# A change to a kernel

A Trainium2 kernel in raw Bass. Each change is traced through the code before it is run; then its result is given, and at the end why.

## The inputs

The reference program's inputs, by name, type and shape:

~~~text
L0_attn_x: float32 [8, 512, 128]
L0_attn_w_qkv: float32 [128, 384]
L0_attn_w_out: float32 [128, 128]
L0_ffn_router_w: float32 [7, 128]
L0_ffn_w_gate: float32 [7, 128, 512]
L0_ffn_w_up: float32 [7, 128, 512]
L0_ffn_w_down: float32 [7, 512, 128]
L0_ffn_sw_gate: float32 [1, 128, 512]
L0_ffn_sw_up: float32 [1, 128, 512]
L0_ffn_sw_down: float32 [1, 512, 128]
L1_attn_W_qkv: float32 [384, 128]
L1_attn_W_out: float32 [128, 128]
L1_ffn_gate_W: float32 [128, 8]
L1_ffn_gate_b: float32 [8]
L1_ffn_W1: float32 [8, 128, 256]
L1_ffn_b1: float32 [8, 256]
L1_ffn_W2: float32 [8, 256, 128]
L1_ffn_b2: float32 [8, 128]
L1_ffn_ln_gamma: float32 [128]
L1_ffn_ln_beta: float32 [128]
~~~

## The kernel

This version passes the check below. Parts that the changes do not touch are left out, as marked.

~~~python
from contextlib import ExitStack
import concourse.bass as bass
from concourse import mybir
F32 = mybir.dt.float32
BF16 = mybir.dt.bfloat16
U32 = mybir.dt.uint32
I32 = mybir.dt.int32
ALU = mybir.AluOpType
ACT = mybir.ActivationFunctionType
AX = mybir.AxisListType
P = 128
D = 128
S = 512
B = 8
NT = S // P
H = 16
DH = D // H
HG = 4
NG = H // HG
# ... lines 20 to 26 stand in the diff
KC = 10
EPS = 1e-5
def attention(nc, X, const, w, scratch, causal, due=None):
    L = "c" if causal else "w"
    KINDS = 1 if causal else 3
    U = 8 if causal else 12
    R = U // HG
    SMU = HG * NT
    MROWS = KINDS * HG * SPLIT
    CUT = 2 if causal else 4
    AHEAD = SMU * (U - CUT) // U
    NE = 2 * HG
    VC = 0 if causal else KC
    with nc.cleanup_on_exit(), ExitStack() as ctx:
        def sb(name, shape, dt=F32):
            return ctx.enter_context(nc.sbuf_tensor(L + name, shape, dt))
        def sem(name):
            return nc.alloc_semaphore(name=L + name)
        QS = sb("qs", [P, H, S], BF16)
        KS = sb("ks", [P, H, S], BF16)
        ML = sb("ml", [SPLIT, 2, 2 * HG, S], BF16)
        E = sb("e", [P, NE, 2 * S])
        V = sb("v", [P, NT, H, 2 * VC + VW])
        VP = V if causal else sb("vp", [P, DIL, H, VW])
        VS = sb("vs", [P, 2, NT, D])
# ... lines 52 to 55 left out
        xnT = sb("xnT", [P, S])
        QK = sb("qk", [P, 2, S])
        QR = sb("qr", [P, 2, S])
        PT = sb("pt", [P, 2, SPLIT, S], BF16)
        TQ = sb("tq", [P, 2, S])
        M = sb("m", [P, HG, NT, NT * DIL])
        MD = sb("md", [P, HG, NT, NT * DIL])
        NM = sb("nm", [P, KINDS * HG, NT])
        NR = sb("nr", [P, KINDS * HG, NT])
        MT = sb("mt", [P, NT, MROWS], BF16)
        MR = sb("mr", [MROWS, S], BF16)
        OS = sb("os", [P, 2, S])
        JUNK = sb("junk", [P, 4, S], BF16) if causal else None
        RL = sb("rl", [P, NT, KINDS * HG, 1])
        PR = sb("pr", [P, NT, KINDS * HG, DH])
        ON = sb("on", [P, NT, D])
        OT = sb("ot", [P, S])
        ST = ctx.enter_context(nc.psum_tensor(L + "st", [P, 2, 2 * S], F32))
# ... lines 74 to 80 stand in the diff
        s_pow = sem("pow")
        s_pj = sem("pj")
        s_vs = sem("vs")
        s_rope = sem("rope")
        s_xt = sem("xt")
# ... lines 86 to 89 left out
        s_vc = sem("vc")
        s_sm = sem("sm")
        s_mx = sem("mx")
# ... lines 93 to 99 stand in the diff
        s_tri = sem("tri")
        s_pv = sem("pv")
        s_ev = sem("ev")
        s_no = sem("no")
# ... lines 104 to 110 stand in the diff
        if due:
            s_yg = [sem(f"yg{i}") for i in range(2)]
        sdram, mdram = scratch
        SLOTS = B * NG
        def slot(n):
# ... lines 116 to 118 left out
            early = [round(i * AHEAD / (U - CUT)) for i in range(U - CUT + 1)]
            at = {}
            def put(i, name, which, *args):
                if 0 <= which < (B if name in SEQ else SLOTS):
                    at.setdefault(i, []).append((name, which, *args))
            put(1, "pv", n - 1, R - 1)
            put(5, "pv", n, 0)
            if causal:
                put(2, "evac", n - 1)
                put(3, "sel", n - 1)
                put(CUT - 1, "maxima", n + 1)
                put(CUT + 1, "rows", n + 1)
                if g == 0:
                    if b == 0:
                        put(0, "norm_stats", 1)
# ... lines 134 to 172 left out
            else:
# ... lines 174 to 191 left out
                if g == 1:
                    put(0, "proj", b + 1, 1)
                    put(0, "parts_out", b + 1, 0)
                    put(1, "part1", b + 1, 1)
                    put(2, "left1", b + 1, 1)
                    put(8, "part2", b + 1, 1)
                    put(8, "left2", b + 1, 1)
                    put(7, "parts_out", b + 1, 1)
                    put(half, "vcopy", b, 3)
                if g == 2:
                    put(0, "stacks", b + 1, 0)
                    put(0, "stacks", b + 1, 1)
                    put(1, "values", b + 1, 0)
                    put(9, "values", b + 1, 1)
                if g == 3:
                    put(0, "stacks", b + 1, 2)
                    put(0, "vcopy", b + 1, 0)
                    put(0, "vcopy", b + 1, 1)
            ev = at.get(-1, [])
            for i in range(U):
                ev.append(("scores", n, i))
                if i < CUT and n + 1 < SLOTS:
                    ev += [("smax", n + 1, AHEAD + j) for j in range(late[i], late[i + 1])]
                if i >= CUT and n + 2 < SLOTS:
# ... lines 216 to 225 stand in the diff
                order += [("rot", 0, side), ("join", 0, side)]
            order += [("part1", 0, side), ("left1", 0, side), ("part2", 0, side), ("left2", 0, side), ("parts_out", 0, side)]
        order += [("stacks", 0, 0), ("stacks", 0, 1), ("stacks", 0, 2), ("values", 0, 0)]
        if not causal:
            order.append(("values", 0, 1))
        order += [("vcopy", 0, 0), ("vcopy", 0, 1)]
        if due:
            order.append(("early", 1))
        order += [("smax", 0, j) for j in range(SMU)]
        order += [("maxima", 0), ("rows", 0)]
        order += [("smax", 1, j) for j in range(AHEAD)]
        order.append(("ready", 0))
        for n in range(SLOTS):
# ... lines 239 to 244 stand in the diff
                "xT": lambda: (s_xt, n + 1),
                "proj": lambda: (s_rope, 4 * n + 2 * more[0] + 1) if causal else (s_pj, 2 * n + more[0] + 1),
                "rot": lambda: (s_rope, 4 * n + 2 * more[0] + 2),
                "values": lambda: (s_vs, NV * n + more[0] + 1),
                "rows": lambda: (s_mr, n + 1),
                "sel": lambda: (s_no, NNO * n + 2),
                "heads_T": lambda: (s_ot, n + 1),
                "out_proj": lambda: (s_res, n + 1),
            }[name]()
        def walk(eng, handlers):
            turn = -1
            for e in order:
# ... lines 257 to 265 stand in the diff
        def window(x, t):
            n = P // DIL
            return x.rearrange("p (f i) -> p f i", f=DIL)[:, :, t * n:(t + 1) * n]
# ... lines 269 to 275 left out
        def _(pe):
            def xT(b, turn):
                pe.wait_ge(s_ln, 2 * b + 2)
                for t in range(NT):
                    m = pe.transpose(MI[:, t * P:(t + 1) * P], xn[:, t, :], const["ident"])
# ... lines 281 to 295 stand in the diff
                if j == 0:
                    pe.wait_ge(s_rd[g], 32 * b + 32)
                if n or j >= 2:
                    pe.wait_ge(s_mx, SMU * n + j - 1)
                keys = (t + 1) * P if causal else S
                pe.matmul(SM[:, j % 2, 0:keys], QS[0:MR0, h, t * P:(t + 1) * P], KS[0:MR0, h, 0:keys], start=True,
                          stop=True, skip_group_check=True).then_inc(s_sm, 1)
            def rows(n, g, b, turn):
                pe.wait_ge(s_ms, 4 * n + 4)
                out = MI[0:MROWS, 0:S // 2].bitcast(BF16)
                for t in range(NT):
                    m = pe.transpose(out[:, t * P:(t + 1) * P], MT[:, t, :], const["ident_b"])
                m.then_inc(s_full, 1)
            def scores(n, g, b, turn, i):
# ... lines 310 to 312 left out
                if i == 0:
                    pe.wait_ge(s_ml, 16 * MRD * (n + 1))
                if n or i >= 2:
                    pe.wait_ge(s_ex, U * n + i - 1)
# ... lines 317 to 323 stand in the diff
                        at = kind * S
                        pe.matmul(st[:, at:at + S], const["ones_b"][0:SPLIT, :], ML[:, g % 2, kind * HG + hs, :],
                                  start=True, stop=False, skip_group_check=True)
                        for t in range(NT):
                            q, k, out = QS[0:MR0, h, :], KS[0:MR0, h, :], st[:, at:at + S]
                            if kind == 0:
                                q, k, out = window(q, t), k[:, t * P:(t + 1) * P], window(out, t)
                            else:
                                q, k, out = q[:, t * P:(t + 1) * P], k[:, t::DIL], out[:, t * P:(t + 1) * P]
                            m = pe.matmul(out, k, q, start=False, stop=(t == NT - 1), skip_group_check=True)
# ... lines 334 to 340 stand in the diff
                pe.wait_ge(s_tri if causal else s_ex, U * n + HG * (r + 1))
                if r == 0:
                    pe.wait_ge(s_vc, n + 1)
                    if n:
                        pe.wait_ge(s_ev, n)
                if not causal and r == 0:
                    for kind in range(2):
                        for t in range(NT):
                            for hs in range(HG):
                                out = OA[VW * hs:VW * (hs + 1), :]
                                e = E[:, e_slot(g, hs), kind * S:(kind + 1) * S]
                                if kind == 0:
                                    out, e = window(out, t), window(e, t)
                                    val = V[:, t, g * HG + hs, 2 * VC:2 * VC + VW]
                                else:
                                    out, e = out[:, t * P:(t + 1) * P], e[:, t * P:(t + 1) * P]
                                    val = VP[:, t, g * HG + hs, :]
                                m = pe.matmul(out, val, e, start=(kind == 0 and t == 0), stop=False,
                                              skip_group_check=True)
                else:
                    blocks = cols(r) if causal else [(2 * (r - 1) + c, c * S, S) for c in range(2)]
                    for kb, at, width in blocks:
                        for hs in range(HG):
                            m = pe.matmul(OA[VW * hs:VW * (hs + 1), S - width:S], V[:, kb, g * HG + hs, 0:VW],
                                          E[:, e_slot(g, HG * r + hs), at:at + width],
                                          start=(causal and kb == 0), stop=(kb == NT - 1), skip_group_check=True)
                m.then_inc(s_pv, 1)
            def sel(n, g, b, turn):
                pe.wait_ge(s_ev, n + 1)
                c = KINDS * HG * OC
                for t in range(NT):
                    m = pe.matmul(MI[:, c * t:c * (t + 1)], OS[:, g % 2, t * P:(t + 1) * P], const["pick"][:, 0:c],
                                  start=True, stop=True, skip_group_check=True)
                m.then_inc(s_full, 1)
            def heads_T(b, turn):
                pe.wait_ge(s_no, NNO * NG * (b + 1))
                for t in range(NT):
                    m = pe.transpose(MI[:, t * P:(t + 1) * P], ON[:, t, :], const["ident"])
                m.then_inc(s_full, 1)
            def out_proj(b, turn):
                pe.wait_ge(s_ot, b + 1)
                for t in range(NT):
                    m = pe.matmul(MI[:, t * P:(t + 1) * P], OT[:, t * P:(t + 1) * P], w["out"], start=True, stop=True)
                m.then_inc(s_full, 1)
            walk(pe, dict(xT=xT, proj=proj, rot=rot, values=values, smax=smax, rows=rows, scores=scores, pv=pv,
                          sel=sel, heads_T=heads_T, out_proj=out_proj))
        @block.scalar
        def _(act):
# ... lines 389 to 397 stand in the diff
                act.activation(out, got, ACT.Copy).then_inc(done, 1)
            def to_phases(out, got):
                return out.rearrange("p (f i) -> p f i", f=DIL), got.rearrange("p (i f) -> p f i", f=DIL)
            def from_phases(out, got):
                return out.rearrange("p (i f) -> p f i", f=DIL), got.rearrange("p (f i) -> p f i", f=DIL)
            def proj(b, turn, side):
                if causal:
# ... lines 405 to 411 stand in the diff
                else:
                    act.wait_ge(s_pj, 2 * b + side + 1)
                if b:
                    act.wait_ge(s_pw[side], 16 * SPLIT * SPLIT * b)
                act.activation(PT[:, side, 0, :], QK[:, side, :], ACT.Copy).then_inc(s_pa[side], 1)
            def part2(b, turn, side):
                act.wait_ge(s_pt[side], NPT * b + NPT - 1)
                act.activation(PT[:, side, 1, :], QR[:, side, :], ACT.Copy).then_inc(s_pa[side], 1)
# ... lines 420 to 426 stand in the diff
                if U * n + i >= NE:
                    act.wait_ge(s_pv, R * n + r - 1)
                width = (sum(c[2] for c in cols(r)) if causal else 2 * S)
                act.activation(E[:, e_slot(g, i), 0:width], ST[:, (U * g + i) % 2, 0:width], ACT.Exp, scale=SCALE
                               ).then_inc(s_ex, 1)
            def evac(n, g, b, turn):
                act.wait_ge(s_pv, R * n + R)
                if n >= 2:
# ... lines 435 to 441 stand in the diff
            def norm_stats(b, turn):
                if due:
                    dve.wait_ge(s_yg[b % 2], 16 * 2 * NT * (b // 2 + 1))
# ... lines 445 to 450 left out
            def norm_rows(b, turn):
                dve.wait_ge(s_pow, 2 * b + 2)
                if b:
                    dve.wait_ge(s_xt, b)
                for t in range(NT):
                    m = dve.tensor_scalar(xn[:, t, :], X[:, b * NT + t, :], mv[:, t, 0:1], rstd[:, t:t + 1],
                                          ALU.subtract, ALU.mult)
                m.then_inc(s_ln, 1)
            def rotate(b, turn, side, second):
                dve.wait_ge(s_full, turn + 1)
                out = TQ[:, 0, :] if not second else TQ[:, 1, :]
                if side:
# ... lines 463 to 469 stand in the diff
                    rotate(b, turn, side, 0)
            def rot(b, turn, side):
                rotate(b, turn, side, 1)
# ... lines 473 to 479 stand in the diff
                    if SMU * n + j >= 4:
                        dve.wait_ge(s_mx, SMU * n + j - 3)
                    dve.tensor_tensor_reduce(JUNK[:, j % 4, 0:keys], SM[:, j % 2, 0:keys], const["mask_wide"][:, S - keys:S], 1.0,
# ... lines 483 to 487 left out
            def maxima(n, g, b, turn):
                dve.wait_ge(s_mx, SMU * (n + 1))
                if causal:
# ... lines 491 to 500 left out
                own = bass.AP(M, 0, [[HG * NT * step, P], [NT * step, HG], [step + 1, DIL], [DIL, NT]])
                dve.tensor_reduce(NM[:, 2 * HG:3 * HG, :], own, AX.X, ALU.max, negate=True).then_inc(s_mp, 1)
# ... lines 503 to 506 left out
                dve.wait_ge(s_mp, 4 * n + 4)
                maxima_parts(n)
# ... lines 509 to 515 stand in the diff
                        dve.tensor_copy(part[:, i], last[:, :, :]).then_inc(s_ms, 1)
                        dve.wait_ge(s_ms, 4 * n + 2 * i + 1)
                    to = NR[:, :, :] if i == 0 else part[:, SPLIT - 1]
                    if i < SPLIT - 1:
                        dve.tensor_tensor(to, last[:, :, :], part[:, i], ALU.subtract).then_inc(s_ms, 1)
                    if i == 0:
                        dve.wait_ge(s_ms, 4 * n + 2)
# ... lines 523 to 529 stand in the diff
                k = KINDS * HG
                got = MI[:, 0:NT * k * OC].rearrange("p (t k c) -> p t k c", t=NT, k=k)
                dve.reciprocal(RL[:, :, :, :], got[:, :, :, DH:OC]).then_inc(s_no, 1)
                dve.wait_ge(s_no, NNO * n + 1)
                if b:
                    dve.wait_ge(s_ot, b)
                out = ON[:, :, g * HG * DH:(g + 1) * HG * DH]
                to = out.rearrange("p t (h c) -> p t h c", h=HG) if causal else PR[:, :, :, :]
                dve.tensor_tensor(to, got[:, :, :, 0:DH], RL[:, :, :, :].broadcast_to([P, NT, k, DH]), ALU.mult
                                  ).then_inc(s_no, 1)
                if causal:
                    return
                dve.wait_ge(s_no, NNO * n + 2)
                dve.tensor_reduce(out, PR[:, :, :, :].rearrange("p t (k h) c -> p t (h c) k", k=KINDS), AX.X,
                                  ALU.add).then_inc(s_no, 1)
            def out_proj(b, turn):
# ... lines 546 to 553 stand in the diff
            def results(b, turn, t, j):
                if j:
                    pool.wait_ge(s_yg[b % 2], 16 * 2 * NT * (b // 2) + 16 * (NT + t))
                gather(b, t, j)
            def gather(b, t, j):
                at = bass.IndirectOffsetOnAxis(ap=due[0][:, j, b * NT + t:b * NT + t + 1], axis=0)
                pool.indirect_dma_start(X[:, b * NT + t, :], None, due[1], at, compute_op=ALU.add
                                        ).then_inc(s_yg[b % 2], 16)
            def early(b, turn):
# ... lines 563 to 567 left out
            if due:
                early(0, None)
            def norm_rows(b, turn):
                pool.wait_ge(s_ln, 2 * b + 1)
# ... lines 572 to 585 stand in the diff
            def left1(b, turn, side):
                pool.wait_ge(s_pa[side], 2 * b + 1)
                pool.tensor_tensor(QR[:, side, :], QK[:, side, :], PT[:, side, 0, :], ALU.subtract).then_inc(s_pt[side], 1)
            def left2(b, turn, side):
                pool.wait_ge(s_pa[side], 2 * b + 2)
                pool.tensor_tensor(PT[:, side, 2, :], QR[:, side, :], PT[:, side, 1, :], ALU.subtract).then_inc(s_pt[side], 1)
            def vcopy(b, turn, g):
                pool.wait_ge(s_vs, NV * (b + 1))
                if b:
                    pool.wait_ge(s_pv, R * (NG * (b - 1) + g + 1))
                for which, (val, c) in enumerate(layouts):
                    m = pool.tensor_copy(val[:, :, g * HG:(g + 1) * HG, c:c + DH],
                                         VS[:, which, :, g * HG * DH:(g + 1) * HG * DH].rearrange(
                                             "p t (h c) -> p t h c", h=HG))
                m.then_inc(s_vc, 1)
            def scores(n, g, b, turn, i):
                if not causal:
                    return
                pool.wait_ge(s_ex, U * n + i + 1)
                (_, at, width), (_, at2, _) = cols(i // HG)
# ... lines 606 to 621 stand in the diff
                    for c in range(SPLIT):
                        r = (a * SPLIT + c) * DH
                        sp.dma_start(sdram[side, r:r + DH].rearrange("d h n -> h d n"),
                                     PT[:, side, (a, c)[side], :]).then_inc(s_pw[side], 16)
            def stacks(b, turn, g):
                if b:
                    sp.wait_ge(s_st, U * (NG * (b - 1) + g + 1))
                for side, dst in ((0, QS), (1, KS)):
                    sp.wait_ge(s_pw[side], 16 * SPLIT * SPLIT * (b + 1))
                    sp.dma_start(dst[0:KR, g * HG:(g + 1) * HG, :], sdram[side, :, g * HG:(g + 1) * HG, :]
# ... lines 632 to 647 stand in the diff
    p = np.arange(P)
    big = np.float32(1e30)
    freqs = (1.0 / np.float32(10000.0) ** (np.arange(0, DH, 2, dtype=np.float32) / DH)).astype(np.float32)
    angle = np.outer(freqs[(p % DH) // 2], np.arange(S, dtype=np.float32)).astype(np.float32)
    pick = np.zeros((P, 3, HG, OC), np.float32)
    for k in range(3):
        for h in range(HG):
            for c in range(OC):
                pick[h * VW + KC * k + c, k, h, c] = 1.0
    parts = {
# ... lines 658 to 661 left out
        "pick": pick.reshape(P, 3 * HG * OC),
# ... lines 663 to 678 left out
    at, n = {}, 0
    for name, a in parts.items():
        at[name] = (n, n + a.shape[1])
        n += a.shape[1]
    return np.concatenate([a.astype(np.float32) for a in parts.values()], axis=1), at
def setup(nc, ctx, c_dram, at, x_dram, X, w0qkv, w0out, w1qkv, w1out):
    def sb(name, shape, dt=F32):
        return ctx.enter_context(nc.sbuf_tensor(name, shape, dt))
    C = sb("const", [P, c_dram.shape[1]])
# ... lines 688 to 693 left out
    const = {name: C[:, a:b] for name, (a, b) in at.items()}
# ... lines 695 to 697 left out
    with nc.cleanup_on_exit(), ExitStack() as inner:
# ... lines 699 to 704 left out
        def _(sp):
# ... lines 706 to 717 left out
        def _(dve):
# ... lines 719 to 726 left out
            dve.tensor_scalar(turned[:, :, 0], pairs[:, :, 1], -1.0, None, ALU.mult).then_inc(s_v, 1)
            dve.tensor_copy(turned[:, :, 1], pairs[:, :, 0]).then_inc(s_v, 1)
        @block.tensor
        def _(pe):
# ... lines 731 to 745 left out
TOP = 8
# ... lines 747 to 753 left out
IN_ROW = 2 * D + 4
Z0 = IN_ROW
MID_ROW = Z0 + D
TT = B * NT
CAP = B * S + P
UN = 4
EBITS = 3
RBITS = 9
# ... lines 762 to 764 left out
class Steps:
    def __init__(self, eng, sem):
        self.eng, self.sem, self.n = eng, sem, 0
    def wait(self):
        if self.n:
            self.eng.wait_ge(self.sem, self.n)
# ... lines 771 to 779 left out
class Routing:
    def __init__(self, nc, ctx, name, const, experts, together, blocks):
        def sb(n, shape, dt=F32):
            return ctx.enter_context(nc.sbuf_tensor(name + n, shape, dt))
        self.const, self.E, self.together, self.N = const, experts, together, blocks
# ... lines 785 to 811 left out
    def choose(self, st, dve, lo, hi):
        wide = [P, hi - lo, TOP]
        V, EQ, LOW, HOT = self.V[:, lo:hi, :], self.EQ[:, lo:hi, :], self.LOW[:, lo:hi], self.HOT[:, :, lo:hi, :]
# ... lines 815 to 853 left out
        E, N, const = self.E, self.N, self.const
# ... lines 855 to 897 left out
    def scatter(self, pool, x, rows, sem, j, tiles):
        for t in tiles:
            at = bass.IndirectOffsetOnAxis(ap=self.IDX[:, j, t:t + 1], axis=0)
            pool.indirect_dma_start(rows, at, x(t), None).then_inc(sem, 16)
def mixture0(nc, X, const, rows_dram, results_dram, SLOT, router, gate, up, down, sgate, sup, sdown):
    with nc.cleanup_on_exit(), ExitStack() as ctx:
        def sb(name, shape, dt=F32):
            return ctx.enter_context(nc.sbuf_tensor("a" + name, shape, dt))
# ... lines 906 to 915 left out
def route_and_share(nc, X, const, route, SLOT, SOURCE, weights, rows_dram, router, gate, up, down, sgate, sup, sdown):
    WG, WU, WD = weights
    with nc.cleanup_on_exit(), ExitStack() as ctx:
        def sb(name, shape, dt=F32):
            return ctx.enter_context(nc.sbuf_tensor("a" + name, shape, dt))
        def sem(name):
            return nc.alloc_semaphore(name="a" + name)
        def ps(name, shape):
            return ctx.enter_context(nc.psum_tensor("a" + name, shape, F32))
# ... lines 925 to 927 left out
        XT = sb("xT", [P, B * S])
        W12 = sb("w12", [P, 2, TT])
        PLACE = sb("place", [P, 2, TT])
        WHICH = sb("which", [P, 2, TT], U32)
# ... lines 932 to 942 left out
        G = ps("g", [P, 2, S])
        U = ps("u", [P, 2, S])
# ... lines 945 to 963 left out
        s_xt = sem("xt")
# ... lines 965 to 978 left out
        TH = TT // 2
# ... lines 980 to 1014 left out
        def walk(handlers):
            for event in events():
                if event[0] in handlers:
                    handlers[event[0]](*event[1:])
        block = ctx.enter_context(nc.Block())
        @block.vector
        def _(dve):
# ... lines 1022 to 1040 left out
            def shift_(b):
                dve.wait_ge(s_rs, 2 * b + 2)
                dve.scalar_tensor_tensor(shift[:, b % 4, :], mv[:, b % 4, :, 0], -1.0, rstd[:, b % 4, :], ALU.mult,
                                         ALU.mult).then_inc(s_sh, 1)
# ... lines 1045 to 1076 left out
            def invert(i):
                for m in range(4 * i, 4 * i + 4):
# ... lines 1079 to 1081 left out
                    dve.tensor_scalar(HB[:, m % RING, :], const["block"], BLOCK[:, j, t:t + 1], TOKEN[:, j, t:t + 1],
                                      ALU.is_equal, ALU.mult).then_inc(s_hb, 1)
            def hidden(n):
# ... lines 1085 to 1087 left out
                dve.tensor_tensor(HT[:, n % 2, :], SG[:, n % 2, :], U[:, n % 2, :], ALU.mult).then_inc(s_h, 1)
# ... lines 1089 to 1101 left out
        def _(sp):
# ... lines 1103 to 1110 left out
            def place(h):
                sp.wait_ge(s_xn, (h + 1) * B // 2)
                sp.wait_ge(s_r, marks["weighed", h])
                for j in range(2):
                    at = j * B * S + h * TH * P
# ... lines 1116 to 1121 left out
        def _(pe):
# ... lines 1123 to 1125 left out
            def turn(b):
                pe.wait_ge(s_xt0, b + 1)
                if b:
                    pe.wait_ge(s_xt, b)
# ... lines 1130 to 1132 left out
            def logits(b):
                pe.wait_ge(s_xt, b + 1)
# ... lines 1135 to 1141 left out
            def gate_(n):
# ... lines 1143 to 1145 left out
                if k == 0:
                    pe.wait_ge(s_xt, b + 1)
# ... lines 1148 to 1170 left out
        def _(act):
# ... lines 1172 to 1178 left out
            def turn(b):
                act.wait_ge(s_tp, b + 1)
                act.copy(XT[:, b * S:(b + 1) * S], TP[:, :]).then_inc(s_xt, 1)
# ... lines 1182 to 1192 left out
        def _(pool):
# ... lines 1194 to 1211 left out
def routed_pass(nc, const, table, source, weights, rows, results):
    L = "ab"
# ... lines 1214 to 1218 left out
    with nc.cleanup_on_exit(), ExitStack() as ctx:
        def sb(name, shape, dt=F32):
            return ctx.enter_context(nc.sbuf_tensor(L + name, shape, dt))
        def sem(name):
            return nc.alloc_semaphore(name=L + name)
        def ps(name, shape):
            return ctx.enter_context(nc.psum_tensor(L + name, shape, F32))
# ... lines 1226 to 1233 left out
        TH = ps("th", [P, S])
# ... lines 1235 to 1237 left out
        s_tx, s_xt, s_up, s_sg, s_h, s_th, s_ht, s_y, s_ys = (sem(n) for n in (
# ... lines 1239 to 1245 left out
        def _(sp):
            for i in range(N):
                q = i % Q
                sp.wait_ge(s_ys, i + 1)
                sp.dma_start(results[i * P:(i + 1) * P], YS[:, q, :]).then_inc(s_out[q], 16)
# ... lines 1251 to 1253 left out
        def _(pe):
            def turn_rows(i):
                pe.wait_ge(s_in[i % Q], 16 * (i // Q) + 16)
                if i:
                    pe.wait_ge(s_xt, i)
                pe.transpose(TX[:, 0:P], XB[:, i % Q, 0:D], const["ident"]).then_inc(s_tx, 1)
            turn_rows(0)
            for i in range(N + 2):
                if i % UN == 0:
                    now = word(pe, i // UN)
                if i < N:
                    pe.wait_ge(s_xt, i + 1)
# ... lines 1266 to 1293 left out
        def _(act):
            for i in range(-1, N + 1):
# ... lines 1296 to 1300 left out
                if 0 <= i + 1 < N:
# ... lines 1302 to 1305 left out
                    act.copy(XT[:, j % 2, :], TX[:, 0:P]).then_inc(s_xt, 1)
# ... lines 1307 to 1313 left out
        def _(dve):
            for i in range(N + 2):
                if i < N:
# ... lines 1317 to 1319 left out
                    dve.tensor_tensor(HH[:, i % 2, :], SG[:, i % 2, :], UP[:, i % 2, 1, 0:F], ALU.mult).then_inc(s_h, 1)
# ... lines 1321 to 1329 left out
        def _(pool):
# ... lines 1331 to 1336 left out
def mixture1(nc, X, const, rounds, out_dram, gate_w, gate_b, w1, b1, w2, b2, gamma, beta):
    with nc.cleanup_on_exit(), ExitStack() as ctx:
        def sb(name, shape, dt=F32):
            return ctx.enter_context(nc.sbuf_tensor("b" + name, shape, dt))
# ... lines 1341 to 1352 left out
def route_gate(nc, X, const, route, weights, rounds, gate_w, gate_b, w1, b1, w2, b2, gamma, beta):
    W1, W2, B1, B2, GA, BE = weights
    with nc.cleanup_on_exit(), ExitStack() as ctx:
        def sb(name, shape, dt=F32):
            return ctx.enter_context(nc.sbuf_tensor("b" + name, shape, dt))
        def sem(name):
            return nc.alloc_semaphore(name="b" + name)
        def ps(name, shape):
            return ctx.enter_context(nc.psum_tensor("b" + name, shape, F32))
# ... lines 1362 to 1397 left out
        def _(dve):
# ... lines 1399 to 1412 left out
            for b in range(B):
# ... lines 1414 to 1418 left out
                dve.scalar_tensor_tensor(shift[:, b % 3, :], mv[:, b % 3, :, 0], -1.0, rstd[:, b % 3, :], ALU.mult,
                                         ALU.mult).then_inc(s_sh, 1)
            st = Steps(dve, s_r)
            wide = [P, TT, TOP]
            V = route.V[:, :, :]
# ... lines 1424 to 1443 left out
        def _(sp):
# ... lines 1445 to 1456 left out
            for r, width in enumerate((IN_ROW, MID_ROW)):
                for e in range(NE1):
                    at = sp.value_load(route.PAD[0:1, r, e:e + 1], min_val=0, max_val=TOP * CAP - P)
                    sp.dma_start(rounds[r][bass.ds(at, P)], ZE[:, 0:width]).then_inc(s_pad, 16)
# ... lines 1461 to 1464 left out
        def _(pe):
# ... lines 1466 to 1487 left out
        def _(act):
# ... lines 1489 to 1505 left out
        def _(pool):
# ... lines 1507 to 1533 left out
def expert_pass(nc, r, const, table, weights, GA, rows, goal):
    L = f"b{r}"
    N = BLOCKS1
    Q = 16
    G = 4
# ... lines 1539 to 1541 left out
    width = MID_ROW if final else IN_ROW
    W1, W2, B1, B2 = weights
    with nc.cleanup_on_exit(), ExitStack() as ctx:
        def sb(name, shape, dt=F32):
            return ctx.enter_context(nc.sbuf_tensor(L + name, shape, dt))
        def sem(name):
            return nc.alloc_semaphore(name=L + name)
        def ps(name, shape):
            return ctx.enter_context(nc.psum_tensor(L + name, shape, F32))
        R = sb("r", [P, Q, MID_ROW])
# ... lines 1552 to 1561 left out
        TH = ps("th", [P, 2, S])
# ... lines 1563 to 1565 left out
        s_tx, s_xt, s_up, s_h, s_th, s_ht, s_y = (sem(n) for n in ("stx", "sxt", "sup", "sh", "sth", "sht", "sy"))
# ... lines 1567 to 1576 left out
        def _(sp):
            for i in range(N):
# ... lines 1579 to 1583 left out
                at = ((pair >> (RBITS * (i % 2))) & ((1 << RBITS) - 1)) * P
                sp.dma_start(R[:, q, 0:width], rows[bass.ds(at, P)]).then_inc(s_in[q], 16)
        @block.tensor
        def _(pe):
            def turn_rows(i):
                pe.wait_ge(s_in[i % Q], 16 * (i // Q) + 16)
                if i > 1:
                    pe.wait_ge(s_xt, i - 1)
                pe.transpose(TX[:, i % 2, 0:P], R[:, i % Q, 0:D], const["ident"]).then_inc(s_tx, 1)
            turn_rows(0)
            for i in range(N + 2):
                if i % UN == 0:
                    now = word(pe, i // UN)
                if i < N:
                    pe.wait_ge(s_xt, i + 1)
# ... lines 1599 to 1625 left out
        def _(act):
            for i in range(-1, N + 2 * G):
                if 0 <= i + 1 < N:
# ... lines 1629 to 1632 left out
                    act.copy(XT[:, j % 2, :], TX[:, j % 2, 0:P]).then_inc(s_xt, 1)
# ... lines 1634 to 1646 left out
        def _(dve):
            for i in range(N + 5):
# ... lines 1649 to 1661 left out
                if final and 0 <= i - 4 < N:
                    j = i - 4
                    dve.wait_ge(s_mv, j + 1)
                    dve.scalar_tensor_tensor(z0(j % Q), z0(j % Q), mv[:, j % (2 * G), 0:1], GA[:, :], ALU.subtract,
                                             ALU.mult).then_inc(s_u, 1)
# ... lines 1667 to 1672 left out
                if 0 <= i - 2 < N:
# ... lines 1674 to 1683 left out
                    else:
# ... lines 1685 to 1687 left out
                        dve.scalar_tensor_tensor(x, y, BOOST, x, ALU.mult, ALU.add).then_inc(s_bo, 1)
        @block.gpsimd
        def _(pool):
            def scatter(i):
                q = i % Q
                to = IN_TOKEN if final else IN_NEXT
                at = bass.IndirectOffsetOnAxis(ap=R[:, q, to:to + 1].bitcast(U32), axis=0)
# ... lines 1695 to 1697 left out
            def power(g):
                at = slice(g % 2 * G, (g % 2 + 1) * G)
# ... lines 1700 to 1702 left out
                pool.tensor_scalar(rstd[:, at], mv[:, at, 1], EPS, None, ALU.add).then_inc(s_rs, 1)
                pool.wait_ge(s_rs, 2 * g + 1)
                pool.tensor_tensor(rstd[:, at], rstd[:, at], const["minus_half"][:, 0:G], ALU.pow).then_inc(s_rs, 1)
# ... lines 1706 to 1724 left out
def build(nc, c, x, w0qkv, w0out, router, gate, up, down, sgate, sup, sdown, w1qkv, w1out, gate_w, gate_b, w1, b1, w2, b2,
          gamma, beta, out):
    at = constants()[1]
    with ExitStack() as ctx:
        X = ctx.enter_context(nc.sbuf_tensor("X", [P, B * NT, D], F32))
        const, attn0, attn1 = setup(nc, ctx, c, at, x, X, w0qkv, w0out, w1qkv, w1out)
# ... lines 1731 to 1735 left out
        results = nc.dram_tensor("results_0", [BLOCKS0 * P, D], F32).ap()
# ... lines 1737 to 1759 left out
~~~

## The check

Each version is built for the chip and then run in the instruction-level simulator with its race detector on. The run must end, and the outputs must be finite and agree with the reference within bounds. A version can fail by a data race, a semaphore race, a deadlock, NaN or inf, wrong values, a read of memory that it has not written, or a refusal by the build. The simulator fills memory that was never written with NaN and refuses most reads of bytes that still belong to an earlier tile. The race detector takes semaphore waits and drains, with what follows from them, as order. Queue order serves between TensorE's matmuls and transposes, except in the row-tile case below; on another engine it does not order a compute instruction's write after an earlier compute instruction's read, whatever the distance. It also counts as data races, when nothing orders them, two engines on one PSUM bank and 32-partition quadrant, reads included; two matmuls from different row tiles of one tiling mode into one bank and quadrant; and two Pool instructions in which different Q7 cores both read or both write the same 16 partitions, the cores being counted from each operand's start partition. A wait on an engine's compute instruction covers its earlier compute instructions. Most reads of SBUF or PSUM bytes last written under another tensor's name are refused, padding included.

## Change 1, to the kernel above

~~~diff
--- before.py
+++ after.py
@@ -20,7 +20,8 @@
 DIL = 4
 SPLIT = 3
 KR = SPLIT * SPLIT * DH
-MR0 = 96
+MR0 = KR
+MR1 = MR0 + SPLIT
 SCALE = float(DH) ** -0.5
 VW = 32
 OC = DH + 1
@@ -74,7 +75,7 @@
         SM = ctx.enter_context(nc.psum_tensor(L + "sm", [P, 2, S], F32))
         OA = ctx.enter_context(nc.psum_tensor(L + "oa", [P, S], F32))
         MI = ctx.enter_context(nc.psum_tensor(L + "mi", [P, S], F32))
-        s_zero = sem("zero")
+        s_ones = sem("ones")
         s_init = sem("init")
         s_ln = sem("ln")
         s_bn = sem("bn")
@@ -93,7 +94,6 @@
         s_mp = sem("mp")
         s_ms = sem("ms")
         s_mr = sem("mr")
-        s_mw = sem("mw")
         s_ml = sem("ml")
         s_st = sem("st")
         s_ex = sem("ex")
@@ -104,7 +104,7 @@
         s_ot = sem("ot")
         s_res = sem("res")
         s_full = sem("full")
-        MRD = 1 if causal else 2
+        MRD = SPLIT if causal else 2 * SPLIT
         NNO = 2 if causal else 3
         NV = 1 if causal else 2
         NPT = 3 if causal else 2
@@ -216,10 +216,11 @@
                     ev += [("smax", n + 2, j) for j in range(early[i - CUT], early[i - CUT + 1])]
                 ev += at.get(i, [])
             return ev
-        SEQ = {"results", "early", "norm_stats", "norm_rows", "xT", "proj", "rot", "join", "part1", "left1", "part2", "left2",
+        SEQ = {"ones", "fill", "results", "early", "norm_stats", "norm_rows", "xT", "proj", "rot", "join", "part1", "left1", "part2", "left2",
                "parts_out", "stacks", "values", "vcopy", "heads_T", "out_proj"}
         BANK = {"xT", "proj", "rot", "values", "rows", "sel", "heads_T", "out_proj"}
         order = [("norm_stats", 0), ("norm_rows", 0), ("xT", 0)]
+        order = [("ones", 0), ("fill", 0)] + order if causal else order + [("ones", 0), ("fill", 0)]
         for side in range(2):
             order.append(("proj", 0, side))
             if causal:
@@ -239,6 +240,13 @@
             order += slot(n)
         order += [("pv", SLOTS - 1, R - 1), ("evac", SLOTS - 1), ("sel", SLOTS - 1), ("heads_T", B - 1), ("out_proj", B - 1)]
         turns = [e for e in order if e[0] in BANK]
+        def bank(b, name, which):
+            if b:
+                return MI[:, :]
+            if name == "values" and causal:
+                return OA[:, :]
+            k = 2 * which + (name == "rot") if causal else which + 2 * (name == "values")
+            return ST[:, k // 2, (k % 2) * S:(k % 2 + 1) * S]
         def emptied(turn):
             name, n, *more = turns[turn]
             return {
@@ -257,9 +265,11 @@
                 turn += e[0] in BANK
                 if e[0] == "ready" and eng is nc.tensor:
                     eng.wait_ge(s_init, 2 * NV)
+                    eng.wait_ge(s_ones, 1)
                 if e[0] not in handlers:
                     continue
-                if e[0] in BANK and eng is nc.tensor and turn:
+                own = e[0] in ("proj", "rot", "values") and e[1] == 0
+                if e[0] in BANK and eng is nc.tensor and turn and not own:
                     eng.wait_ge(*emptied(turn - 1))
                 of = (e[1],) if e[0] in SEQ else (e[1], e[1] % NG, e[1] // NG)
                 handlers[e[0]](*of, turn, *e[2:])
@@ -281,15 +291,18 @@
                 m.then_inc(s_full, 1)
             def proj(b, turn, side):
                 pe.wait_ge(s_xt, b + 1)
-                pe.matmul(MI[:, :], w["qkv"][:, side * D:(side + 1) * D], xnT[:, :], start=True, stop=True
+                pe.matmul(bank(b, "proj", side), w["qkv"][:, side * D:(side + 1) * D], xnT[:, :], start=True, stop=True
                           ).then_inc(s_full, 1)
             def rot(b, turn, side):
-                pe.matmul(MI[:, :], w["rot"][:, side * D:(side + 1) * D], xnT[:, :], start=True, stop=True
+                pe.wait_ge(s_xt, b + 1)
+                pe.matmul(bank(b, "rot", side), w["rot"][:, side * D:(side + 1) * D], xnT[:, :], start=True, stop=True
                           ).then_inc(s_full, 1)
             def values(b, turn, which):
+                pe.wait_ge(s_xt, b + 1)
+                to = bank(b, "values", which)
                 for t in range(NT):
                     tok = xnT[:, t * P:(t + 1) * P] if which == 0 else xnT[:, t::DIL]
-                    m = pe.matmul(MI[:, t * P:(t + 1) * P], tok, w["qkv"][:, 2 * D:3 * D], start=True, stop=True)
+                    m = pe.matmul(to[:, t * P:(t + 1) * P], tok, w["qkv"][:, 2 * D:3 * D], start=True, stop=True)
                 m.then_inc(s_full, 1)
             def smax(n, g, b, turn, j):
                 h, t = g * HG + j // NT, j % NT
@@ -317,7 +330,7 @@
                 st = ST[:, u % 2, :]
                 if causal:
                     for kb, at, width in cols(i // HG):
-                        m = pe.matmul(st[:, at:at + width], KS[:, h, kb * P:(kb + 1) * P], QS[:, h, kb * P:S],
+                        m = pe.matmul(st[:, at:at + width], KS[0:MR1, h, kb * P:(kb + 1) * P], QS[0:MR1, h, kb * P:S],
                                       start=True, stop=True, skip_group_check=True)
                 elif i < HG:
                     for kind in range(2):
@@ -334,7 +347,7 @@
                 else:
                     for c in range(2):
                         kb = 2 * (i // HG - 1) + c
-                        m = pe.matmul(st[:, c * S:(c + 1) * S], KS[:, h, kb * P:(kb + 1) * P], QS[:, h, :],
+                        m = pe.matmul(st[:, c * S:(c + 1) * S], KS[0:MR1, h, kb * P:(kb + 1) * P], QS[0:MR1, h, :],
                                       start=True, stop=True)
                 m.then_inc(s_st, 1)
             def pv(n, g, b, turn, r):
@@ -389,9 +402,8 @@
             def xT(b, turn):
                 if b:
                     act.wait_ge(s_vs, NV * b)
-                lay(turn, xnT[:, :], s_xt)
-            def lay(turn, out, done, order=None):
-                got = MI[:, :]
+                lay(turn, MI[:, :], xnT[:, :], s_xt)
+            def lay(turn, got, out, done, order=None):
                 if order and not causal:
                     out, got = order(out, got)
                 act.wait_ge(s_full, turn + 1)
@@ -405,7 +417,7 @@
                     return
                 if b:
                     act.wait_ge(s_pt[side], NPT * b)
-                lay(turn, QK[:, side, :], s_pj, None if side else to_phases)
+                lay(turn, bank(b, "proj", side), QK[:, side, :], s_pj, None if side else to_phases)
             def part1(b, turn, side):
                 if causal:
                     act.wait_ge(s_pt[side], NPT * b + 1)
@@ -420,7 +432,7 @@
             def values(b, turn, which):
                 if b:
                     act.wait_ge(s_vc, NG * b)
-                lay(turn, VS[:, which, :, :].rearrange("p t d -> p (t d)"), s_vs)
+                lay(turn, bank(b, "values", which), VS[:, which, :, :].rearrange("p t d -> p (t d)"), s_vs)
             def scores(n, g, b, turn, i):
                 act.wait_ge(s_st, U * n + i + 1)
                 r = i // HG
@@ -435,7 +447,7 @@
                     act.wait_ge(s_no, NNO * (n - 1))
                 act.activation(OS[:, g % 2, :], OA[:, :], ACT.Copy).then_inc(s_ev, 1)
             def heads_T(b, turn):
-                lay(turn, OT[:, :], s_ot, from_phases)
+                lay(turn, MI[:, :], OT[:, :], s_ot, from_phases)
             walk(act, dict(xT=xT, proj=proj, part1=part1, part2=part2, values=values, scores=scores, evac=evac, heads_T=heads_T))
         @block.vector
         def _(dve):
@@ -463,7 +475,7 @@
                     dve.wait_ge(s_pt[0], NPT * b + 1)
                 elif b:
                     dve.wait_ge(s_pt[1], NPT * (b - 1) + 1)
-                dve.tensor_tensor(out, MI[:, :], const["sin"] if second else const["cos"], ALU.mult
+                dve.tensor_tensor(out, bank(b, "rot" if second else "proj", side), const["sin"] if second else const["cos"], ALU.mult
                                   ).then_inc(s_rope, 1)
             def proj(b, turn, side):
                 if causal:
@@ -473,7 +485,7 @@
             def smax(n, g, b, turn, j):
                 hs, t = j // NT, j % NT
                 dve.wait_ge(s_sm, SMU * n + j + 1)
-                if causal and j == 0 and not (isinstance(n, int) and n == 0):
+                if causal and j == 0 and n:
                     dve.wait_ge(s_ms, 4 * n)
                 if causal:
                     keys = (t + 1) * P
@@ -509,7 +521,7 @@
             def maxima_parts(n):
                 if n:
                     dve.wait_ge(s_mr, n)
-                part = MT[:, :, :].rearrange("p t (k s) -> p s k t", s=SPLIT)
+                part = MT[:, :, :].rearrange("p t (s k) -> p s k t", s=SPLIT)
                 for i in range(SPLIT):
                     last = NM if i == 0 else NR
                     if i < SPLIT - 1:
@@ -523,7 +535,7 @@
             def rows(n, g, b, turn):
                 dve.wait_ge(s_full, turn + 1)
                 if n:
-                    dve.wait_ge(s_mw, 16 * n)
+                    dve.wait_ge(s_ml, 16 * MRD * n)
                 dve.tensor_copy(MR[:, :], MI[0:MROWS, 0:S // 2].bitcast(BF16)).then_inc(s_mr, 1)
             def sel(n, g, b, turn):
                 dve.wait_ge(s_full, turn + 1)
@@ -546,8 +558,9 @@
                 dve.wait_ge(s_full, turn + 1)
                 now = X[:, bass.ds(b * NT, NT), :].rearrange("p t d -> p (t d)")
                 dve.tensor_tensor(now, now, MI[:, :], ALU.add).then_inc(s_res, 1)
-            dve.memset(QS[:, :, :], 0.0).then_inc(s_zero, 1)
-            walk(dve, dict(norm_stats=norm_stats, norm_rows=norm_rows, proj=proj, rot=rot, smax=smax, maxima=maxima,
+            def ones(b, turn):
+                dve.memset(KS[64:96, :, :], -1.0 if causal else 1.0).then_inc(s_ones, 1)
+            walk(dve, dict(ones=ones, norm_stats=norm_stats, norm_rows=norm_rows, proj=proj, rot=rot, smax=smax, maxima=maxima,
                            rows=rows, sel=sel, out_proj=out_proj))
         @block.gpsimd
         def _(pool):
@@ -572,14 +585,13 @@
                 pool.tensor_scalar(rstd[:, :], mv[:, :, 1], EPS, None, ALU.add).then_inc(s_pow, 1)
                 pool.wait_ge(s_pow, 2 * b + 1)
                 pool.tensor_tensor(rstd[:, :], rstd[:, :], const["minus_half"][:, 0:NT], ALU.pow).then_inc(s_pow, 1)
-            norm_rows(0, None)
-            pool.memset(KS[:, :, :], -1.0 if causal else 1.0).then_inc(s_zero, 1)
             layouts = ((V, 2 * VC),) if causal else ((V, 2 * VC), (VP, KC))
-            for val, _ in layouts:
-                pool.memset(val[:, :, :, :], 0.0).then_inc(s_init, 1)
-            pool.wait_ge(s_init, NV)
-            for val, c in layouts:
-                pool.memset(val[:, :, :, c + DH:c + OC], float(KINDS)).then_inc(s_init, 1)
+            def fill(b, turn):
+                for val, _ in layouts:
+                    pool.memset(val[:, :, :, :], 0.0).then_inc(s_init, 1)
+                pool.wait_ge(s_init, NV)
+                for val, c in layouts:
+                    pool.memset(val[:, :, :, c + DH:c + OC], float(KINDS)).then_inc(s_init, 1)
             def join(b, turn, side):
                 pool.wait_ge(s_rope, 4 * b + 2 * side + 2)
                 pool.tensor_tensor(QK[:, side, :], TQ[:, 0, :], TQ[:, 1, :], ALU.add).then_inc(s_pt[side], 1)
@@ -606,16 +618,12 @@
                 e = E[:, e_slot(g, i), 0:2 * at2].rearrange("p (c q) -> p c q", c=2)[:, :, 0:P]
                 pool.affine_select(e, e, [[0, 2], [1, P]], ALU.is_ge, 0.0, base=0, channel_multiplier=-1
                                    ).then_inc(s_tri, 1)
-            def later_rows(b, turn):
-                if b:
-                    norm_rows(b, turn)
-            walk(pool, dict(results=results, early=early, norm_rows=later_rows, join=join, left1=left1, left2=left2, vcopy=vcopy, scores=scores))
+            walk(pool, dict(results=results, early=early, fill=fill, norm_rows=norm_rows, join=join, left1=left1, left2=left2, vcopy=vcopy, scores=scores))
         @block.sync
         def _(sp):
-            sp.wait_ge(s_zero, 2)
             def parts_out(b, turn, side):
                 sp.wait_ge(s_pt[side], NPT * (b + 1))
-                if side == 0 and not (isinstance(b, int) and b == 0):
+                if side == 0 and b:
                     for g in range(NG):
                         sp.wait_ge(s_rd[g], 32 * b)
                 for a in range(SPLIT):
@@ -632,16 +640,15 @@
                                  ).then_inc(s_rd[g], 16)
             def rows(n, g, b, turn):
                 sp.wait_ge(s_mr, n + 1)
-                if n:
-                    sp.wait_ge(s_ml, 16 * MRD * n)
-                sp.dma_start(mdram, MR[:, :]).then_inc(s_mw, 16)
-                sp.wait_ge(s_mw, 16 * (n + 1))
                 if n >= 2:
                     sp.wait_ge(s_st, U * (n - 1))
-                rows_ = mdram.rearrange("(k s) n -> s k n", s=SPLIT)
-                sp.dma_start(QS[MR0:MR0 + SPLIT, g * HG:(g + 1) * HG, :], rows_[:, 0:HG, :]).then_inc(s_ml, 16)
-                if not causal:
-                    sp.dma_start(ML[:, g % 2, :, :], rows_[:, HG:3 * HG, :]).then_inc(s_ml, 16)
+                for i in range(SPLIT):
+                    k = KINDS * HG * i
+                    sp.dma_start(QS[MR0 + i:MR0 + i + 1, g * HG:(g + 1) * HG, :],
+                                 MR[k:k + HG, :]).then_inc(s_ml, 16)
+                    if not causal:
+                        sp.dma_start(ML[i:i + 1, g % 2, :, :],
+                                     MR[k + HG:k + 3 * HG, :]).then_inc(s_ml, 16)
             walk(sp, dict(parts_out=parts_out, stacks=stacks, rows=rows))
 def constants():
     import numpy as np
~~~

### Trace

1. Hunks in order.
 - Constants: `MR0` goes from 96 to `KR` = 3·3·8 = 72; `MR1` = 75.
 - Semaphores: `s_zero` and `s_mw` go, `s_ones` comes; `MRD` becomes 3 (causal) or 6 (window).
 - Order: events `ones` and `fill` come first in the causal pass, but after `("xT", 0)` in the window pass.
 - `bank()`: block 0's projections use ST or OA; `own` drops the emptied wait; PE gains a wait on `s_ones` at "ready".
 - PE `rot` and `values` gain `s_xt` waits; `scores` operands are cut to `[0:MR1]`.
 - `lay` takes its source as an argument; MT is laid out (s k); MR's reuse now waits on `s_ml`.
 - The QS memset goes. DVE's `ones` writes `KS[64:96, :, :]`. Pool's fills become an event.
 - SP: `wait_ge(s_zero, 2)` goes; `rows` copies MR to QS and ML directly.

2. Rows of the contraction. `stacks` writes `dst[0:KR]`, partitions 0..71. `rows` writes QS 72, 73, 74, one per i. KS 72..74 come from `ones`. Scores read 0..74 of both, and `smax` reads 0..71. Does any read reach an unwritten row? QS 75..127 is no longer read, so the missing zero fill is harmless. KS 72..74 are written before "ready", where PE waits `s_ones` ≥ 1. This closes. Start partition 64 with 32 partitions stays in one quadrant.

3. MT layout. `"p t (s k) -> p s k t"` puts split i at rows KINDS·HG·i onward. In the window pass that is 12i: `MR[k:k+4]` goes to QS and `MR[k+4:k+12]` to ML, 8 rows for `2 * HG`. In the causal pass it is 4i to 4i+3. This agrees with the former `rows_[:, 0:HG]` and `rows_[:, HG:3 * HG]`. MROWS is 12 or 36, covered by the copy into MR.

4. `s_ml` counts. Three or six DMAs of 16 per slot give 48 or 96, equal to 16·MRD. PE waits for 16·MRD·(n+1); DVE's MR overwrite waits for 16·MRD·n. Can slot n+1's copies add to the count before slot n's are complete? SP first waits `s_mr` ≥ n+2, and that copy by DVE waited for the full `s_ml` of slot n. The sum cannot mix. QS rows of a group return after four slots and ML after two; `s_st` ≥ U·(n−1) covers slots up to n−2. Closed.

5. Banks for block 0. ST is [P, 2, 1024] fp32, four 2 KiB banks. Causal k is 0 for proj 0, 1 for rot 0, 2 for proj 1, 3 for rot 1, with values in OA. Window k is 0 and 1 for proj, 2 and 3 for values. Every one is separate, so dropping the emptied wait among them leaves no bank shared. The first later BANK event is `("rows", 0)`, which waits for `emptied` of the last values event, `s_vs` ≥ NV; ACT's read is then over, and its earlier reads with it. DVE's causal reads of ST precede its `s_mr`, which leads through `s_ml` to `scores`. MI after `xT` is covered by the `s_xt` wait in `proj`. No collision here.

6. KS writers. DVE `ones` writes partitions 64..95 of all 16 heads. SP's `stacks(0, g)` writes KS partitions 0..71. They overlap on 64..71, so the two writes must be ordered, or the memset could replace stack rows. Formerly SP began with `sp.wait_ge(s_zero, 2)`, and that wait is removed. What replaces it?

7. Causal pass. `order = [("ones", 0), ("fill", 0)] + order`, so `ones` is the first DVE event. The chain is: DVE rotate increments `s_rope`; Pool `join` waits `s_rope` ≥ 4b+2·side+2 (4 for side 1) and increments `s_pt[1]`; SP `parts_out` waits `s_pt[1]` ≥ 3 and increments `s_pw[1]`; `stacks` waits `s_pw[1]` ≥ 144. A wait on a DVE instruction covers its earlier ones, `ones` among them. Ordered.

8. Window pass. `order + [("ones", 0), ("fill", 0)]` gives norm_stats, norm_rows, xT, ones, fill, then proj, part1, left1, part2, left2, parts_out for each side, then stacks. DVE's queue is thus norm_stats(0), norm_rows(0), `ones`. Which DVE signal after `ones` reaches `stacks(0, 0)`?
 - PE `xT` waits `s_ln` ≥ 2, raised by norm_rows, before `ones`.
 - ACT lays xnT (`s_xt`), PE `proj` waits `s_xt` ≥ 1, ACT's `proj` lays QK and raises `s_pj`.
 - ACT `part1` waits `s_pj`, raises `s_pa`; Pool `left1` waits `s_pa`, raises `s_pt`; ACT `part2` waits `s_pt`; Pool `left2` follows.
 - SP `parts_out` waits `s_pt[side]` ≥ 2, then `stacks` waits `s_pw[1]` ≥ 144.
 No link comes from DVE after `norm_rows`. `join` and `rot` events are absent in this pass (added only under `if causal`), and DVE's own `proj` acts only when causal.

9. Could `s_ones` enter another way? Its only printed wait is `eng.wait_ge(s_ones, 1)` under `eng is nc.tensor` at "ready", after the first `stacks` events in the order. SP's queue, `parts_out` and `stacks`, contains no wait on it, and SP's removed wait was the only one covering this fill. Pool's `fill` waits only on `s_init`. Pool's `norm_rows(0)` waits `s_ln` ≥ 1, again earlier than `ones`. DVE's next event is `smax(0)`, which itself depends on `s_rd`, raised by those `stacks`; it comes after, so gives no ordering to the first groups' DMAs. The suspicion stands: the memset of KS 64..71 and the DMA into KS 64..71 have no path between them.

10. Would time hide it? The memset is likely long done when the DMA starts, so the values would be right; but the detector goes by semaphore order. The Trainium skill states that engines are unsynchronised and meet only through semaphores, so program position orders nothing between DVE and a DMA issued by SP.

11. Remaining places. The source `MR[k:k+HG, :]` is [4, 512] against a destination [1, 4, 512]: equal element counts, partition taken from dim 0 on each side; whether the builder accepts the differing ranks is not shown. `build`'s calls stand in omitted lines, but setup returns `attn0, attn1`, and the window branch exists.

12. Weighing. Counts, layouts and banks close. The one fault is in the window pass, on every schedule: `ones` on DVE against the `stacks` DMA into KS partitions 64..71, since the order moved `ones` after `norm_rows` and no SP wait covers it. The forecast is a data race on KS.

Verdict before the run: it fails with a data race (chance of passing: 8 in 100).

### Result

The version failed with a data race.

~~~text
RaceCondition: Single-core race (core 0)
WRITE(wks) without proper synchronization with prior op WRITE(wks) which is DVE instruction #20, but this WRITE is only synchronized with DVE instructions through #19. The current op is SDMA packets on HWDGE queue of SP (qSPDynamicHW) engines 0,1,2,3,4,5,6,7,8,9,10,11 (#32 on engine 0).
Prior Instruction I-7205 : DVE Memset out=[dt.bfloat16@wks_set+524288:[[8192, 32], [1, 8192]]] mode=Const constant=16256  update:S[wones]++1
Current Instruction I-9428 :  SP DMACopy wait:S[wpwk]>=144 out=[dt.bfloat16@wks_set:[[8192, 72], [1, 2048]]] in=[dt.bfloat16@qk_parts_set+589824:[[8192, 72], [1, 2048]]] queue=qSPDynamicHW mode=Copy oob_is_err=True cce_op=AluOpType.bypass single_packet=False ant_dge_precooked=True  update:S[wrd0]+=16
~~~

## Trying a fix

Steps 6 to 9 found this. DVE #20 is the window `ones` memset (16256 is bf16 1.0; 32 partitions). SP's `stacks(0, 0)` writes 72, overlapping on KS 64..71; its `wpwk` ≥ 144 reaches DVE only through #19. SP must wait for `s_ones` in `stacks`, which leaves `parts_out` free.

~~~diff
--- before.py
+++ after.py
@@ -633,4 +633,5 @@
                                      PT[:, side, (a, c)[side], :]).then_inc(s_pw[side], 16)
             def stacks(b, turn, g):
+                sp.wait_ge(s_ones, 1)
                 if b:
                     sp.wait_ge(s_st, U * (NG * (b - 1) + g + 1))
~~~

The first `stacks` call waits for the memset itself, so every later KS stack DMA on SP follows it, and `smax` follows through `s_rd`. No deadlock arises: `ones` follows only `norm_rows(0)`, which needs nothing from `stacks`. The count reaches 1 once and stays there, so repeated waits pass. The remaining risk is a second fault that this race hid, in the block 0 banks or the direct MR copies; the recounts of both close. Chance of passing: 87 in 100.

The patched version passed the check.

The run confirms that the wait in `stacks` closes the race and that it hides no second fault within the check; the patched version was not run on a chip. It cures the fault and keeps the whole change. It orders slightly more than the fault needs: the QS DMA, which comes first in `stacks`, also waits though only KS needs it. In the causal pass the wait repeats an order that already held. The printed code shows no other place to mend.

## Why change 1 failed

The deciding rule, that semaphore waits and what follows from them give order between engines, comes from the check; the Trainium skill's overview page likewise says that engines synchronise only through semaphores. In the passing kernel `sp.wait_ge(s_zero, 2)` ordered the KS memset before the stack DMAs. The `s_pt` wait in `parts_out` also did so, because Pool issued that memset before its `left1` and `left2`. The change both deleted the first wait and moved the memset to DVE, where in the window pass no signal that SP's waits before the first `stacks` DMAs lead back to follows it. On a chip the hazard is real: a late memset would put 1.0 over key rows. Whether a run is harmed is not settled.

The trace in hindsight. Right for the right cause. Steps 6 to 9 decided it, and they hold but for one clause. Step 9 calls SP's removed wait "the only one covering this fill"; in the passing kernel the fill was a Pool memset ahead of `left1` and `left2`, so the `s_pt` wait in `parts_out` covered it too. The missing path in the changed version does not depend on that clause. Another detail is too broad: step 2's "Scores read 0..74 of both" does not hold for the window pass's first HG scores, which read `QS[0:MR0, ...]` and `KS[0:MR0, ...]`, rows 0 to 71; its conclusion stands. Step 10's "likely long done" is an unmeasured guess. Step 11 left open whether the builder takes the [4, 512] source against a [1, 4, 512] destination; the patched version keeps those lines and passes, so the build accepts them. It adds only the SP wait in `stacks`, so no fault that the check finds is left in the counts, layouts and banks of steps 2 to 5. The trace named no second fault.

To carry over. When a memset moves to another engine or to another place in a queue, or a wait that covered it is deleted, trace, in each variant of the order, whether some signal raised after the memset reaches every DMA that writes the same partitions.
